# A change to a kernel

A Trainium2 kernel in raw Bass. Each change is traced through the code before it is run; then its result is given, and at the end why.

## The inputs

From the reference program:

~~~python
kernel_name = 'mk_gnn_ffn_d2_gnn_r8_52bdd5'
~~~

The reference program's inputs, by name, type and shape:

~~~text
x: float32 [6250, 256]
src: int32 [200000]
dst: int32 [200000]
edge_type_8: int32 [200000]
L0_gnn_weight: float32 [8, 256, 256]
L0_gnn_h_bias: float32 [256]
L0_gnn_loop_weight: float32 [256, 256]
L0_ffn_W_gat: float32 [256, 16]
L0_ffn_att_src: float32 [4, 4]
L0_ffn_att_dst: float32 [4, 4]
L0_ffn_b_gat: float32 [16]
L0_ffn_ln_gamma: float32 [16]
L0_ffn_ln_beta: float32 [16]
L0_ffn_W1: float32 [4, 256, 512]
L0_ffn_b1: float32 [4, 512]
L0_ffn_W2: float32 [4, 512, 256]
L0_ffn_b2: float32 [4, 256]
L0_ffn_edge_index: int32 [2, 131072]
L1_gnn_W_self: float32 [256, 256]
L1_gnn_W_neigh: float32 [256, 256]
L1_ffn_W_fx: float32 [256, 512]
L1_ffn_b_fx: float32 [512]
L1_ffn_W_x: float32 [256, 512]
L1_ffn_b_x: float32 [512]
L1_ffn_W_slice: float32 [64, 64]
L1_ffn_b_slice: float32 [64]
L1_ffn_W_q: float32 [64, 64]
L1_ffn_W_k: float32 [64, 64]
L1_ffn_W_v: float32 [64, 64]
L1_ffn_W_out: float32 [512, 256]
L1_ffn_b_out: float32 [256]
L1_ffn_temperature: float32 [1, 8, 1, 1]
~~~

## The kernel

This version passes the check below. Parts that the changes do not touch are left out, as marked.

~~~python
from contextlib import ExitStack
import concourse.bass as bass
from concourse import mybir
F32 = mybir.dt.float32
I32 = mybir.dt.int32
BF16 = mybir.dt.bfloat16
ALU = mybir.AluOpType
ACT = mybir.ActivationFunctionType
AX_X = mybir.AxisListType.X
RMAX = bass.bass_isa.ReduceOp.max
P = 128
D = 256
KH = D // P
N = 6250
NW = -(-N // P)
# ... lines 16 to 39 left out
GROUND = -(-GITEMS // P)
GSPACE = 8192
MAIN = -(-(GT * N // GSPACE + NW + 16) // TURN) * TURN
REST = GITEMS - MAIN
TRASH = NW
KEYBIT = 0x40000000
HALFW = 25
STEP = 12
PARTS = 3
DENSE = 6
DWINDOWS = (1, 2, 2, 4, 4, 4)
DSTEPS = (16, 8, 8, 8, 8, 8)
DWIDE = max(DWINDOWS)
LOGD = 14
DTILES = 1 << LOGD - 7
DGROUPS = DTILES // 2
DPARTS = (1 << LOGD) // FLAT
DLOWS = (DENSE << LOGD) // (GROUP * P)
HEADS, EXPERTS = 4, 4
HE = HEADS * EXPERTS
SRCW = HE + HEADS
DSTW = 2 * HEADS
FF = 512
NB = FF // P
ACCW = D + 1
BANK = 512
NOWHERE = 8191
# ... lines 67 to 72 stand in the diff
    body(0, 0)
    body(1, 1)
    with eng.Fori(1, NW // 2) as i:
        body(2 * i, 0)
        body(2 * i + 1, 1)
    body(NW - 1, 0)
def wait_if(eng, sem, value):
    if not isinstance(value, int) or value > 0:
        eng.wait_ge(sem, value)
class Named:
    pass
class Phase(ExitStack):
    def __init__(self, nc):
        super().__init__()
        self.nc, self.sems = nc, []
    def semaphore(self, name):
        self.sems.append(self.nc.alloc_semaphore(name))
        return self.sems[-1]
    def __exit__(self, *raised):
        out = super().__exit__(*raised)
        if raised[0] is None:
            self.nc.clear_and_free_semaphores(self.sems)
            self.nc.all_engine_barrier()
        return out
def stand(eng, sem, value, passed):
    if not isinstance(value, int) or value > 0:
        eng.wait_ge(sem, value)
        eng.sem_inc(passed, 1)
class Chain:
    def __init__(self, eng, sem):
        self.eng, self.sem, self.n = eng, sem, 0
# ... lines 104 to 108 left out
def constants(nc, b, m):
    with Phase(nc) as ctx:
        sem = lambda name: ctx.semaphore(name)
        sb = lambda name, shape, dt=F32: ctx.enter_context(nc.sbuf_tensor(name, shape, dt))
# ... lines 113 to 115 left out
        stored = sem("c_stored")
# ... lines 117 to 262 left out
def row_statistics(nc, b, use, counts=None, shifted=False):
    with Phase(nc) as ctx:
# ... lines 265 to 267 left out
        counted = ctx.semaphore(f"{use}_counted")
        combined = ctx.semaphore(f"{use}_combined")
        rooted = ctx.semaphore(f"{use}_rooted")
# ... lines 271 to 312 left out
    cut = lambda t: t[:, :].rearrange("p (a u b o c) -> p a u b o c", u=2, b=1 << (k - 1 - j), o=2, c=1 << j)
# ... lines 314 to 322 left out
    cut = lambda t: t[:, :].rearrange("p (a o c) -> p a o c", o=2, c=reach)
# ... lines 324 to 342 left out
def relation_table(nc, b, m):
# ... lines 344 to 357 left out
    with Phase(nc) as ctx:
        sem = lambda name: ctx.semaphore(name)
        sb = lambda name, shape, dt=F32: ctx.enter_context(nc.sbuf_tensor(name, shape, dt))
# ... lines 361 to 387 left out
        stored = [sem(f"r_stored{s}") for s in range(2)]
# ... lines 389 to 393 left out
        cleared = sem("r_cleared")
# ... lines 395 to 430 left out
        def _(eng):
# ... lines 432 to 437 left out
            eng.sem_inc(cleared, 1)
            for t in range(EARLY):
                if t >= RING:
                    eng.wait_ge(summed, t - RING + 1)
                    eng.sem_inc(cleared, 1)
# ... lines 443 to 445 left out
        def _(eng):
# ... lines 447 to 537 left out
            def add(g):
# ... lines 539 to 541 left out
                for side, mask in ((0, b.ewithin), (1, b.ebeyond)):
                    window = b.x[:, bass.ds(w + side, 1), :].rearrange("p a c -> p (a c)")
                    count = b.counted[:, bass.ds(w + side, 1)]
                    eng.scalar_tensor_tensor(window, sums[g % 2][:, 0:D], mask[:, g:g + 1], window,
                                             ALU.mult, ALU.add).then_inc(added, 1)
                    eng.scalar_tensor_tensor(count, sums[g % 2][:, D:ACCW], mask[:, g:g + 1], count,
# ... lines 548 to 563 left out
            for t in range(EARLY):
                if t % 2 == 0:
                    wait_if(eng, summed, t - RING + 1)
                    eng.tensor_scalar(onehot[t % RING][:, :], b.ramp[:, 0:P], b.edst[:, t:t + 1], None,
                                      ALU.is_equal).then_inc(matched[0], 1)
# ... lines 569 to 633 left out
        def _(eng):
# ... lines 635 to 649 left out
            def match(t):
                n = t // 2
                wait_if(eng, matched[1], n - 1)
                eng.activation(away[n % 2][:, :], b.ramp[:, 0:P], ACT.Abs, bias=b.edst[:, t:t + 1], scale=-1.0).then_inc(parted, 1)
                wait_if(eng, summed, t - RING + 1)
                eng.wait_ge(parted, n + 1)
                eng.activation(onehot[t % RING][:, :], away[n % 2][:, :], ACT.Relu, bias=b.ones[:, 0:1],
                               scale=-1.0).then_inc(matched[1], 1)
            for w in range(NW):
                if w % RUN >= MINE:
                    eng.activation(b.x[:, w, :], b.x[:, w, :], ACT.Identity, bias=b.shift[:, w:w + 1],
                                   scale=b.rstd[:, w:w + 1]).then_inc(normed[1], 1)
# ... lines 662 to 680 left out
def relation_sums(nc, b, m, table):
    ONEHOTS = BODY
    SUMS = 2
    SLOTS = (3, 11)
# ... lines 685 to 692 left out
    with Phase(nc) as ctx:
        sem = lambda name: ctx.semaphore(name)
        sb = lambda name, shape, dt=F32: ctx.enter_context(nc.sbuf_tensor(name, shape, dt))
# ... lines 696 to 726 left out
        laid = sem("e1_laid")
# ... lines 728 to 731 left out
        cleared = sem("e1_cleared")
# ... lines 733 to 745 left out
        stored = sem("d_stored")
# ... lines 747 to 816 left out
        def _(eng):
# ... lines 818 to 820 left out
            for t in range(TILES):
                if t >= BODY:
                    eng.wait_ge(summed, t - BODY + 1)
                    eng.sem_inc(cleared, 1)
# ... lines 825 to 827 left out
        def _(eng):
# ... lines 829 to 1007 left out
            def add(g):
# ... lines 1009 to 1014 left out
                for side, mask in ((0, b.within), (1, b.beyond)):
                    window = b.accs[:, bass.ds(w + side, 1), :].rearrange("p a c -> p (a c)")
                    eng.scalar_tensor_tensor(window, sums[g % SUMS][:, 0:ACCW], mask[:, n:n + 1], window,
                                             ALU.mult, ALU.add).then_inc(added, 1)
            def lay(c, f):
                eng.wait_ge(flipped, c * FILLS + f + 1)
                wait_if(eng, multiplied, c)
                eng.tensor_copy(turned[:, :, 2 * f * P:2 * (f + 1) * P],
                                turning[:, :].rearrange("p (k n) -> p k n", k=KH)).then_inc(laid, 1)
# ... lines 1024 to 1031 left out
            for t in range(TILES):
                wait_if(eng, summed, t - ONEHOTS + 1)
                eng.tensor_scalar(onehot[t % ONEHOTS][:, :], b.ramp[:, 0:P], b.edst[:, EARLY + t:EARLY + t + 1], None,
                                  ALU.is_equal).then_inc(matched, 1)
# ... lines 1036 to 1046 left out
                if t >= BODY and t % BODY in SLOTS:
# ... lines 1048 to 1053 left out
        def _(eng):
# ... lines 1055 to 1068 left out
            def put(c, f):
                if f < FILLS:
                    wait_if(eng, laid, c * FILLS + f)
# ... lines 1072 to 1077 left out
                if f == FILLS:
                    eng.wait_ge(laid, (c + 1) * FILLS)
# ... lines 1080 to 1103 left out
def neighbour_sums(nc, b, table):
# ... lines 1105 to 1107 left out
    AHEAD = 8
    LATER = 6
# ... lines 1110 to 1122 left out
    with Phase(nc) as ctx:
        sem = lambda name: ctx.semaphore(name)
        sb = lambda name, shape, dt=F32: ctx.enter_context(nc.sbuf_tensor(name, shape, dt))
# ... lines 1126 to 1138 left out
        cleared = sem("e2_cleared")
# ... lines 1140 to 1143 left out
        fetched = [sem(f"e2_fetched{s}") for s in range(AHEAD)]
# ... lines 1145 to 1153 left out
        def _(eng):
            for g in range(GROUPS):
# ... lines 1156 to 1158 left out
                eng.dma_start(loads[:, g % AHEAD, :], table[bass.ds(low, P), :]).then_inc(fetched[g % AHEAD], 16)
            for s in range(AHEAD):
                eng.wait_ge(fetched[s], 16 * (GROUPS // AHEAD))
        @block_ctx.scalar
        def _(eng):
            def mark(g):
                s = g % 2
                wait_if(eng, rowed, g - 1)
                for two in range(2):
                    c = column(2 * g + two)
                    eng.activation(away[s][:, two, :], b.ramp[:, 0:P], ACT.Abs, bias=b.dsrc[:, c:c + 1],
                                   scale=-1.0).then_inc(parted, 1)
                wait_if(eng, tallied, g - MARKS // 2 + 1)
                eng.wait_ge(parted, 2 * (g + 1))
                eng.activation(row[g % (MARKS // 2)][:, :, :], away[s][:, :, :], ACT.Relu, bias=b.ones[:, 0:1],
                               scale=-1.0).then_inc(rowed, 1)
# ... lines 1175 to 1186 left out
        def _(eng):
# ... lines 1188 to 1190 left out
            for t in range(TILES):
                if t >= BODY:
                    eng.wait_ge(summed, t - BODY + 1)
                    eng.sem_inc(cleared, 1)
# ... lines 1195 to 1197 left out
        def _(eng):
            a, k = Chain(eng, added), Chain(eng, taken)
            def add(g):
# ... lines 1201 to 1206 left out
                for side, mask in ((0, b.within), (1, b.beyond)):
                    window = b.accs[:, bass.ds(w + side, 1), 0:D].rearrange("p a c -> p (a c)")
                    a.did(eng.scalar_tensor_tensor(window, sums[g % 2][:, 0:D], mask[:, FROM // GROUP + g:FROM // GROUP + g + 1],
                                                   window, ALU.mult, ALU.add))
            def mark(g):
                wait_if(eng, tallied, g - MARKS // 2 + 1)
                for tile in (2 * g, 2 * g + 1):
                    eng.tensor_scalar(place[tile % MARKS][:, 0:wide(g) * P], rampw[:, 0:wide(g) * P],
                                      b.ddst[:, column(tile):column(tile) + 1], None, ALU.is_equal).then_inc(marked, 1)
# ... lines 1216 to 1226 left out
            for t in range(TILES):
                wait_if(eng, summed, t - ONEHOTS + 1)
                eng.tensor_scalar(onehot[t % ONEHOTS][:, :], b.ramp[:, 0:P], b.edst[:, FROM + t:FROM + t + 1], None,
                                  ALU.is_equal).then_inc(matched, 1)
                for g in groups_at[t]:
                    mark(g)
                    if g % DGROUPS == LATER and g > DGROUPS:
# ... lines 1234 to 1241 left out
        def _(eng):
# ... lines 1243 to 1251 left out
            def inner(g):
# ... lines 1253 to 1260 left out
                eng.wait_ge(fetched[g % AHEAD], 16 * (g // AHEAD + 1))
# ... lines 1262 to 1281 left out
def far_edges(nc, b, table, rows, use, reach, targets):
    with Phase(nc) as ctx:
        sem = lambda name: ctx.semaphore(name)
        sb = lambda name, shape, dt=F32: ctx.enter_context(nc.sbuf_tensor(name, shape, dt))
# ... lines 1286 to 1301 left out
        cleared = sem(f"{use}_cleared")
        passed = sem(f"{use}_passed")
        block = ctx.enter_context(nc.Block())
        @block.gpsimd
        def _(eng):
            far = eng.value_load(reach[0:1, 0:1], min_val=-NP, max_val=NP)
            eng.memset(got[:, D:ACCW], 1.0).then_inc(counted, 1)
            with eng.If(far > P - 1):
                eng.dma_start(edsti[:, :], targets).then_inc(brought, 16)
                with eng.Fori(0, NT) as t:
                    eng.wait_ge(indexed, t + 1)
                    eng.sem_inc(cleared, 1)
                    eng.indirect_dma_start(got[:, 0:D], None, table, bass.IndirectOffsetOnAxis(
                        ap=index[:, 0:1], axis=0)).then_inc(gathered, 16)
                eng.sem_inc(cleared, 1)
        @block.vector
        def _(eng):
            far = eng.value_load(reach[0:1, 0:1], min_val=-NP, max_val=NP)
            with eng.If(far > P - 1):
                eng.wait_ge(brought, 16)
                eng.sem_inc(added, 1)
                with eng.Fori(0, NT) as t:
# ... lines 1324 to 1330 left out
                    stand(eng, prepared, t * 2 + 2, passed)
                    with eng.Fori(0, NW) as w:
# ... lines 1333 to 1336 left out
                        eng.tensor_scalar(onehot[:, :], b.ramp[:, 0:P], shifted[:, 0:1], None,
                                          ALU.is_equal).then_inc(matched, 1)
# ... lines 1339 to 1344 left out
        def _(eng):
            far = eng.value_load(reach[0:1, 0:1], min_val=-NP, max_val=NP)
            eng.wait_ge(counted, 1)
            eng.sem_inc(cleared, 1)
            with eng.If(far > P - 1):
                eng.sem_inc(summed, 1)
                with eng.Fori(0, NT) as t:
                    eng.wait_ge(gathered, 16 * (t + 1))
                    eng.sem_inc(cleared, 1)
# ... lines 1354 to 1357 left out
                eng.sem_inc(cleared, 1)
def add_relations(nc, b, m):
    with Phase(nc) as ctx:
        bias = ctx.enter_context(nc.sbuf_tensor("a_bias", [P, D], F32))
        loaded = ctx.semaphore("a_loaded")
        done = ctx.semaphore("a_done")
        block = ctx.enter_context(nc.Block())
        @block.sync
        def _(eng):
            eng.dma_start(bias[:, :], m["h_bias"].rearrange("(a d) -> a d", a=1).broadcast_to([P, D])).then_inc(loaded, 16)
            eng.wait_ge(loaded, 16)
        @block.vector
        def _(eng):
# ... lines 1371 to 1376 left out
            v.did(eng.tensor_tensor(b.x[:, :, :], b.x[:, :, :],
                                    bias[:, :].unsqueeze(1).broadcast_to([P, NW, D]), ALU.add))
            v.settled()
def attention_inputs(nc, b, m, a):
    WAYS = 4
    AHEAD = 2
    with Phase(nc) as ctx:
        sem = lambda name: ctx.semaphore(name)
        sb = lambda name, shape, dt=F32: ctx.enter_context(nc.sbuf_tensor(name, shape, dt))
        wgat = sb("g_wgat", [P, KH, HE])
        att = sb("g_att", [P, 2, HE])
        xn = [sb(f"g_xn{s}", [P, D]) for s in range(WAYS)]
# ... lines 1389 to 1392 left out
        turned = [ctx.enter_context(nc.psum_tensor(f"g_turned{s}", [P, BANK], F32)) for s in range(WAYS)]
# ... lines 1394 to 1403 left out
        stored = sem("g_stored")
# ... lines 1405 to 1421 left out
        def _(eng):
# ... lines 1423 to 1427 left out
            for w in range(NW):
                wait_if(eng, transposed, w - WAYS + 1)
                eng.tensor_scalar(xn[w % WAYS][:, :], b.x[:, w, :], b.mean[:, w:w + 1], b.rstd[:, w:w + 1],
# ... lines 1431 to 1457 left out
        def _(eng):
            def turn(w):
                eng.wait_ge(normed, w + 1)
                wait_if(eng, copied, w - WAYS + 1)
                for k in range(KH):
                    mm = eng.transpose(turned[w % WAYS][:, k * P:(k + 1) * P], xn[w % WAYS][:, k * P:(k + 1) * P], b.ident[:, :])
# ... lines 1464 to 1478 left out
        def _(eng):
            for w in range(NW):
                eng.wait_ge(transposed, w + 1)
                eng.activation(b.xt[:, :, w * P:(w + 1) * P], turned[w % WAYS][:, 0:D].rearrange("p (k n) -> p k n", k=KH),
                               ACT.Copy).then_inc(copied, 1)
            eng.wait_ge(copied, NW)
def far_peaks(nc, b, a):
    with Phase(nc) as ctx:
        sem = lambda name: ctx.semaphore(name)
        sb = lambda name, shape, dt=F32: ctx.enter_context(nc.sbuf_tensor(name, shape, dt))
# ... lines 1489 to 1496 left out
        masked = sb("q_masked", [P, HEADS, P])
# ... lines 1498 to 1502 left out
        values = sb("q_values", [P, REST, SRCW])
# ... lines 1504 to 1512 left out
        cleared = sem("q_cleared")
        laid = sem("q_laid")
# ... lines 1515 to 1518 left out
        passed = sem("q_passed")
        raising = sem("q_raising")
        kept = sem("q_kept")
        chosen = sem("q_chosen")
        fetched = sem("q_fetched")
# ... lines 1524 to 1535 left out
        def _(eng):
# ... lines 1537 to 1540 left out
            eng.memset(values[:, :, HE:SRCW], 0.0).then_inc(numbered, 1)
            with eng.If(wide > 0):
                with eng.Fori(0, GITEMS) as t:
                    eng.wait_ge(indexed, t + 1)
                    eng.sem_inc(cleared, 1)
# ... lines 1546 to 1548 left out
                eng.sem_inc(cleared, 1)
                eng.dma_start(a.target_rows.rearrange("(w p) c -> p w c", p=P), trows[:, :, :]).then_inc(kept, 16)
                eng.wait_ge(kept, 16)
                with eng.Fori(0, REST) as t:
                    eng.wait_ge(chosen, 2 * t + 2)
                    eng.sem_inc(cleared, 1)
                    eng.indirect_dma_start(got[:, :], None, a.source_rows, bass.IndirectOffsetOnAxis(
                        ap=index[:, 0:1], axis=0)).then_inc(fetched, 16)
                    eng.indirect_dma_start(tgot[:, :], None, a.target_rows, bass.IndirectOffsetOnAxis(
                        ap=tindex[:, 0:1], axis=0)).then_inc(fetched, 16)
                eng.sem_inc(cleared, 1)
            eng.memset(top[0:1, 0:1], 0.0).then_inc(cleared, 1)
        @block.vector
        def _(eng):
            wide = eng.value_load(a.wide[0:1, 0:1], min_val=0, max_val=1)
            eng.wait_ge(numbered, 3)
            with eng.If(wide > 0):
                eng.tensor_copy(a.peak[:, :, :], a.rows[:, :, HE:SRCW]).then_inc(started, 1)
                eng.wait_ge(started, 1)
                with eng.Fori(0, GITEMS) as t:
# ... lines 1569 to 1572 left out
                    for h in range(HEADS + 1):
                        scale = got[:, HE + h:HE + h + 1] if h < HEADS else target[:, 0:1]
                        eng.tensor_scalar(diagonal[:, h, :], b.ident[:, :], scale, None,
                                          ALU.mult).then_inc(laid, 1)
# ... lines 1577 to 1579 left out
                    stand(eng, copied, 2 * (t + 1), passed)
                    with eng.Fori(0, NW) as w:
                        n = (t * NW + w) * STEPS
                        eng.tensor_scalar(match[:, :], across[:, HEADS, :], node[:, bass.ds(w, 1)], None,
                                          ALU.is_equal).then_inc(stepped, 1)
                        eng.wait_ge(stepped, n + 1)
                        eng.tensor_scalar(floor[:, :], match[:, :], 1.0, -LOWEST, ALU.subtract,
                                          ALU.mult).then_inc(stepped, 1)
                        for h in range(HEADS):
                            eng.tensor_tensor(masked[:, h, :], across[:, h, :], match[:, :],
                                              ALU.mult).then_inc(stepped, 1)
                        eng.wait_ge(stepped, n + 2 + HEADS)
                        eng.tensor_tensor(masked[:, :, :], masked[:, :, :],
# ... lines 1593 to 1595 left out
                        eng.tensor_reduce(top[:, :], masked[:, :, :], AX_X, ALU.max).then_inc(stepped, 1)
# ... lines 1597 to 1599 left out
                        stand(eng, stepped, n + 5 + HEADS, passed)
# ... lines 1601 to 1606 left out
                with eng.Fori(0, REST) as t:
                    eng.tensor_copy(index[:, :], a.esrc[:, bass.ds(t + MAIN, 1)]).then_inc(chosen, 1)
                    eng.tensor_scalar(tindex[:, :], a.edst[:, bass.ds(t + MAIN, 1)], float(NP - 1), None,
                                      ALU.min).then_inc(chosen, 1)
                    eng.wait_ge(fetched, 32 * t + 32)
                    eng.tensor_copy(values[:, bass.ds(t, 1), :].rearrange("p a c -> p (a c)"), got[:, :]).then_inc(brought, 1)
                    eng.tensor_copy(points[:, bass.ds(t, 1), :].rearrange("p a c -> p (a c)"), tgot[:, :]).then_inc(brought, 1)
                    stand(eng, brought, 2 * t + 2, passed)
                f = Chain(eng, figured)
                logit = values[:, :, HE:SRCW]
# ... lines 1617 to 1631 left out
                f.did(eng.tensor_tensor(by_head(values[:, :, 0:HE]), by_head(values[:, :, 0:HE]),
# ... lines 1633 to 1637 left out
                with eng.Fori(0, REST) as t:
                    eng.wait_ge(added, t * NW + 1)
                    eng.tensor_copy(current[:, :], values[:, bass.ds(t, 1), :].rearrange("p a c -> p (a c)")).then_inc(current_at, 1)
                    eng.tensor_copy(target[:, :], effective[:, bass.ds(t, 1)]).then_inc(current_at, 1)
                    stand(eng, current_at, 2 * t + 2, passed)
                    with eng.Fori(0, NW) as w:
# ... lines 1644 to 1646 left out
                        eng.tensor_scalar(match[:, :], b.ramp[:, 0:P], shifted[:, 0:1], None,
                                          ALU.is_equal).then_inc(placed, 1)
# ... lines 1649 to 1652 left out
                eng.tensor_copy(masked[:, 0, 0:1], top[:, 0:1]).then_inc(copied, 1)
            eng.sem_inc(ready, 1)
        @block.scalar
        def _(eng):
            eng.wait_ge(ready, 1)
            eng.activation(values[:, :, HE:SRCW], values[:, :, HE:SRCW], ACT.Exp).then_inc(powered, 1)
        @block.tensor
        def _(eng):
            wide = eng.value_load(a.wide[0:1, 0:1], min_val=0, max_val=1)
            with eng.If(wide > 0):
                with eng.Fori(0, GITEMS) as t:
                    eng.wait_ge(laid, (HEADS + 1) * (t + 1))
# ... lines 1665 to 1673 left out
                eng.sem_inc(cleared, 1)
def attention_rows(nc, b, a):
    with Phase(nc) as ctx:
        raised = ctx.enter_context(nc.sbuf_tensor("w_raised", [P, NW, HEADS], F32))
        rest = ctx.enter_context(nc.sbuf_tensor("w_rest", [P, NW, DSTW], F32))
        done = ctx.semaphore("w_done")
# ... lines 1680 to 1705 left out
def edge_items(nc, b, m, a):
    COLS = GROUND * P
    with Phase(nc) as ctx:
        sem = lambda name: ctx.semaphore(name)
        sb = lambda name, shape, dt=F32: ctx.enter_context(nc.sbuf_tensor(name, shape, dt))
# ... lines 1711 to 1716 left out
        passed = sb("i_passed", [P, GROUND, NW])
# ... lines 1718 to 1738 left out
        stored = sem("i_stored")
# ... lines 1740 to 1754 left out
        def _(eng):
# ... lines 1756 to 1767 left out
            step(eng.tensor_tensor(passed[:, :, :], item[:, :].unsqueeze(2).broadcast_to([P, GROUND, NW]),
                                   start[:, :].unsqueeze(1).broadcast_to([P, GROUND, NW]), ALU.is_ge))
            step(eng.tensor_reduce(window[:, :], passed[:, :, :], AX_X, ALU.add))
# ... lines 1771 to 1820 left out
def attention_edges(nc, b, m, a):
# ... lines 1822 to 1827 left out
    with Phase(nc) as ctx:
        sem = lambda name: ctx.semaphore(name)
        sb = lambda name, shape, dt=F32: ctx.enter_context(nc.sbuf_tensor(name, shape, dt))
# ... lines 1831 to 1852 left out
        picked = [ctx.enter_context(nc.psum_tensor(f"t_picked{s}", [P, BANK], F32)) for s in range(2)]
# ... lines 1854 to 1860 left out
        stored = [sem(f"t_stored{s}") for s in range(2)]
        indexed = sem("t_indexed")
        cleared = sem("t_cleared")
# ... lines 1864 to 1891 left out
        first_turn = lambda t, n: isinstance(t, int) and t < n
        last_turn = lambda t, n: isinstance(t, int) and t >= TURNS - n
        @block.sync
        def _(eng):
# ... lines 1896 to 1899 left out
            def store(u, w, e):
                eng.wait_ge(biased, u + 1)
                rows = a.first[e, bass.ds(w * P, PAIR), :].rearrange("(w p) d -> p w d", p=P)
                if isinstance(w, int) and w == NW - 2:
# ... lines 1904 to 1906 left out
            def body(t, s, w, e):
                if not last_turn(t, 2):
                    lay(t + 2, s)
                if isinstance(t, int) and t == UNITS:
# ... lines 1911 to 1913 left out
                elif e is not None and not first_turn(t, 1):
                    store(t - 1, 2 * (PAIRS - 2) if isinstance(w, int) else w - 2, EXPERTS - 1)
# ... lines 1916 to 1927 left out
        def _(eng):
            def body(t, s, w, e):
                eng.wait_ge(indexed, t + 1)
                eng.sem_inc(cleared, 1)
                if not first_turn(t, 2):
                    eng.wait_ge(valued, t - 1)
                    eng.sem_inc(cleared, 1)
# ... lines 1935 to 1939 left out
        def _(eng):
# ... lines 1941 to 1945 left out
            def activate(u, s, e):
                if not first_turn(u, 2):
                    eng.wait_ge(projected, u - 1)
                for g in range(2):
                    eng.wait_ge(multiplied, 2 * u + g + 1)
                    for j in (2 * g, 2 * g + 1):
                        act = eng.activation(hidden[s][:, j, :], raw[g][:, j % 2, :], ACT.Gelu, bias=b1[:, e * NB + j:e * NB + j + 1])
# ... lines 1953 to 1962 left out
        def _(eng):
            def copy(t, s):
                eng.tensor_copy(index[s][:, :], a.esrc[:, bass.ds(TURN * t, TURN)]).then_inc(indexed, 1)
            def match(t, s):
                wait_if(eng, looked, t - 1)
                eng.wait_ge(spread[s], 8 * (t - s) + 16)
                eng.tensor_scalar(pick[s][:, :, :], near[s][:, :, :], a.partition[:, 0:1], None,
                                  ALU.is_equal).then_inc(matched, 1)
            def put(t, s):
                wait_if(eng, summed, t - 1)
                for q in range(TURN):
                    eng.tensor_scalar(place[s][:, q, :], ramp[:, :], a.near[:, bass.ds(TURN * t + q, 1)], None,
                                      ALU.is_equal).then_inc(placed, 1)
            def lift(t, s):
                n = LIFTS * t
                part = lambda c: picked[s][:, 0:TURN * WIDTH].rearrange("p (t c d) -> p t c d", t=TURN, c=PARTS)[:, :, c, :]
# ... lines 1979 to 2010 left out
            def bias(u, s, e):
# ... lines 2012 to 2016 left out
            def body(t, s, w, e):
# ... lines 2018 to 2023 left out
                if e is not None and not first_turn(t, 1) or isinstance(t, int) and t == UNITS:
                    bias(t - 1, 1 - s, e - 1 if e else EXPERTS - 1)
# ... lines 2026 to 2039 left out
        def _(eng):
# ... lines 2041 to 2046 left out
            def look(t, s, column):
                eng.wait_ge(matched, t + 1)
                if not isinstance(t, int) or t >= 2:
                    eng.wait_ge(lifted, LIFTS * t - 2 * LIFTS + 3)
                for q in range(TURN):
                    mm = eng.matmul(picked[s][:, q * WIDTH:(q + 1) * WIDTH], pick[s][:, q, :],
# ... lines 2053 to 2062 left out
            def hide(u, w, e):
                for g in range(2):
                    if not first_turn(u, 1):
                        eng.wait_ge(activated, 2 * u - 1 + g)
                    for j in (2 * g, 2 * g + 1):
                        for k in range(KH):
                            mm = eng.matmul(raw[g][:, j % 2, :], w1[:, e, k, j * P:(j + 1) * P],
                                            b.xt[:, k, bass.ds(w * P, PAIR)], start=(k == 0), stop=(k == KH - 1))
                    mm.then_inc(multiplied, 1)
# ... lines 2072 to 2080 left out
            def body(t, s, w, e):
                if e is not None:
                    hide(t, w, e)
                if not last_turn(t, 1):
                    look(t + 1, 1 - s, columns(t + 1))
                if e is not None and not first_turn(t, 1) or isinstance(t, int) and t == UNITS:
# ... lines 2087 to 2097 left out
def gates(nc, b, m, a):
    with Phase(nc) as ctx:
        sb = lambda name, shape, dt=F32: ctx.enter_context(nc.sbuf_tensor(name, shape, dt))
        sem = lambda name: ctx.semaphore(name)
# ... lines 2102 to 2129 left out
        def _(eng):
# ... lines 2131 to 2164 left out
            step(eng.tensor_tensor(mixed[:, :, :], mixed[:, :, :], wide(stat[:, 3, :]), ALU.mult))
            step(eng.tensor_tensor(mixed[:, :, :], mixed[:, :, :], param(1), ALU.mult))
            step(eng.tensor_tensor(mixed[:, :, :], mixed[:, :, :], param(2), ALU.add))
            step(eng.tensor_reduce(score[:, :, :], mixed[:, :, :].rearrange("p w (h e) -> p w e h", e=EXPERTS),
                                   AX_X, ALU.add))
            step(eng.tensor_scalar(score[:, :, :], score[:, :, :], 1.0 / HEADS, None, ALU.mult))
            n = 0
            for i in range(EXPERTS):
                for j in range(EXPERTS):
                    if i != j:
                        v.did(eng.tensor_tensor(beaten[:, n, :], score[:, :, j], score[:, :, i],
                                                ALU.is_ge if j < i else ALU.is_gt))
                        n += 1
            v.did(eng.tensor_reduce(stat[:, 0, :], score[:, :, :], AX_X, ALU.max))
            v.settled()
            step(eng.tensor_reduce(rank[:, :, :].rearrange("p w e -> p e w"),
                                   beaten[:, :, :].rearrange("p (i j) w -> p i w j", i=EXPERTS), AX_X, ALU.add))
            eng.tensor_tensor(score[:, :, :], score[:, :, :],
                              stat[:, 0, :].unsqueeze(2).broadcast_to([P, NW, EXPERTS]),
                              ALU.subtract).then_inc(asked, 1)
            eng.wait_ge(weighed, 3)
            step(eng.scalar_tensor_tensor(score[:, :, :], rank[:, :, :], 1.5, score[:, :, :], ALU.is_lt, ALU.mult))
            step(eng.tensor_reduce(stat[:, 0, :], score[:, :, :], AX_X, ALU.add))
            step(eng.reciprocal(stat[:, 1, :], stat[:, 0, :]))
            step(eng.tensor_tensor(a.gate[:, :, :], score[:, :, :],
                                   stat[:, 1, :].unsqueeze(2).broadcast_to([P, NW, EXPERTS]), ALU.mult))
# ... lines 2191 to 2196 stand in the diff
        mixed = [ctx.enter_context(nc.psum_tensor(f"m_mixed{s}", [P, BANK], F32)) for s in range(BANKS)]
# ... lines 2198 to 2203 stand in the diff
        first = a.first.rearrange("e (w p) d -> w p e d", p=P)
        @block.sync
# ... lines 2206 to 2211 stand in the diff
        @block.scalar
# ... lines 2213 to 2219 stand in the diff
        def _(eng):
# ... lines 2221 to 2238 stand in the diff
            count(NW - 1)
            eng.wait_ge(counted, NW)
def sparse_table(nc, b, m):
# ... lines 2242 to 2247 stand in the diff
        with eng.Fori(1, NW // WAYS) as i:
            body([(WAYS * i + q, q) for q in range(WAYS)])
        body([(NW - 1, 0)])
    with Phase(nc) as ctx:
        sem = lambda name: ctx.semaphore(name)
        sb = lambda name, shape, dt=F32: ctx.enter_context(nc.sbuf_tensor(name, shape, dt))
        weights = sb("n_weights", [P, KH, 2, D])
        xn = [sb(f"n_xn{s}", [P, D]) for s in range(2)]
        xt = [sb(f"n_xt{s}", [P, KH, P]) for s in range(2)]
# ... lines 2257 to 2263 stand in the diff
        normed = sem("n_normed")
        transposed = sem("n_transposed")
        copied = sem("n_copied")
        multiplied = sem("n_multiplied")
        evacuated = sem("n_evacuated")
        brought = sem("n_brought")
# ... lines 2270 to 2275 stand in the diff
        stored = [sem(f"n_stored{s}") for s in range(WAYS)]
        block = ctx.enter_context(nc.Block())
        table = m["table2"].rearrange("(w p) d -> w p d", p=P)
        @block.sync
        def _(eng):
            for n, source in enumerate((m["W_self"], m["W_neigh"])):
                eng.dma_start(weights[:, :, n, :], source.rearrange("(k p) d -> p k d", p=P)).then_inc(loaded, 16)
            eng.dma_start(b.esrc[:, :], m["src_cols"]).then_inc(brought, 16)
            eng.dma_start(b.edst[:, :], m["scr_edst"]).then_inc(brought, 16)
            eng.dma_start(b.dsrc[:, :], m["scr_dsrc"]).then_inc(brought, 16)
            eng.dma_start(b.ddst[:, :], m["scr_ddst"]).then_inc(brought, 16)
            eng.dma_start(b.dfirst[:, :], m["scr_dfirst"].rearrange("(a g) -> a g", a=1)).then_inc(brought, 16)
            eng.dma_start(b.dwindow[:, :], m["scr_dwindow"].rearrange("(a g) -> a g", a=1)).then_inc(brought, 16)
            eng.dma_start(b.failed[:, :], m["scr_failed"]).then_inc(brought, 16)
            def body(few):
                for w, q in few:
                    eng.wait_ge(chosen, w + 1)
                    eng.dma_start(table[w], sparse[q][:, :]).then_inc(stored[q], 16)
            each_few(eng, body)
            for q in range(WAYS):
                eng.wait_ge(stored[q], 16 * (NW // WAYS + (q == 0)))
            eng.wait_ge(loaded, 32)
# ... lines 2298 to 2308 stand in the diff
            def search(few):
                earlier = lambda w, q: (w - q) * (2 * ROUNDS // WAYS)
                for r in range(ROUNDS):
                    values = lambda q: full[q][:, 1, :] if r == 0 else left[q][:, :]
                    for w, q in few:
                        if r == 0:
                            eng.wait_ge(evacuated, w + 1)
                        stand(eng, picked[q], earlier(w, q) + 2 * r, passed)
# ... lines 2317 to 2329 stand in the diff
                search(here(0))
                search(here(GROUP4))
            pair(0)
            with eng.Fori(1, NW // WAYS) as i:
                pair(i)
            search([(NW - 1, 0)])
            eng.wait_ge(brought, 112)
            eng.tensor_scalar(b.edst[:, 0:DENSE * DTILES], b.edst[:, 0:DENSE * DTILES], 0.0, b.failed[:, 0:1],
                              ALU.mult, ALU.subtract).then_inc(checked, 1)
# ... lines 2339 to 2345 stand in the diff
                eng.wait_ge(normed, w + 1)
                wait_if(eng, copied, w - 1)
                eng.transpose(turned[s][:, 0:P], xn[s][:, 0:P], b.ident[:, :])
                eng.transpose(turned[s][:, P:D], xn[s][:, P:D], b.ident[:, :]).then_inc(transposed, 1)
            def body(w, s):
                if not (isinstance(w, int) and w == NW - 1):
                    turn(w + 1, 1 - s)
                eng.wait_ge(copied, w + 1)
                wait_if(eng, evacuated, w - 1)
                for k in range(KH):
                    mm = eng.matmul(product[s][:, :], xt[s][:, k, :],
                                    weights[:, k, :, :].rearrange("p n d -> p (n d)"),
                                    start=(k == 0), stop=(k == KH - 1))
                mm.then_inc(multiplied, 1)
            eng.wait_ge(loaded, 32)
            turn(0, 0)
            each_window(eng, body)
        @block.scalar
        def _(eng):
            def norm(w):
                wait_if(eng, transposed, w - 1)
                eng.activation(xn[w % 2][:, :], b.x[:, w, :], ACT.Identity, bias=b.shift[:, w:w + 1],
                               scale=b.rstd[:, w:w + 1]).then_inc(normed, 1)
            def copy(w):
                eng.wait_ge(transposed, w + 1)
# ... lines 2371 to 2376 stand in the diff
            for w in range(NW):
                if w + 2 < NW:
# ... lines 2379 to 2389 stand in the diff
        done = ctx.semaphore("d_done")
        block = ctx.enter_context(nc.Block())
        @block.vector
        def _(eng):
            v = Chain(eng, done)
            v.did(eng.reciprocal(share[:, :], b.degree[:, :]))
            v.settled()
            v.did(eng.tensor_tensor(b.acc[:, :, 0:D], b.acc[:, :, 0:D],
                                    share[:, :].unsqueeze(2).broadcast_to([P, NW, D]), ALU.mult))
            v.settled()
            v.did(eng.tensor_tensor(b.x[:, :, :], b.x[:, :, :], b.acc[:, :, 0:D], ALU.add))
            v.settled()
def attention_phase(nc, b, m):
    with Phase(nc) as ctx:
        sb = lambda name, shape, dt=F32: ctx.enter_context(nc.sbuf_tensor(name, shape, dt))
        a = Named()
        a.rows = sb("rows", [P, NW, SRCW])
        a.drows = sb("drows", [P, NW, DSTW])
        a.peak = sb("peak", [P, NW, HEADS])
        a.gate = sb("gate", [P, NW, EXPERTS])
        a.wide = sb("wide", [1, 1], I32)
        a.over = sb("over", [1, 1])
        a.first = nc.dram_tensor("first_outputs", [EXPERTS, NP, D], F32).ap()
        a.source_rows = nc.dram_tensor("source_rows", [NP, SRCW], F32).ap()
        a.target_rows = nc.dram_tensor("target_rows", [NP, DSTW], F32).ap()
        a.near_rows = nc.dram_tensor("near_rows", [GROUND * P, P], BF16).ap()
        with ExitStack() as edges:
# ... lines 2417 to 2423 left out
            with nc.sbuf_tensor("edst_items", [P, GROUND * P], F32) as a.edst:
# ... lines 2425 to 2433 left out
def slice_weights(nc, b, m, f):
    with Phase(nc) as ctx:
        sem = lambda name: ctx.semaphore(name)
        sb = lambda name, shape: ctx.enter_context(nc.sbuf_tensor(name, shape, F32))
# ... lines 2438 to 2444 left out
        bias = ctx.enter_context(nc.psum_tensor("l_bias", [P, BANK], F32))
# ... lines 2446 to 2464 left out
        def _(eng):
# ... lines 2466 to 2476 left out
            v.did(eng.tensor_tensor(f.blogit[:, :].rearrange("p (h g) -> p h g", h=SH),
                                    bias[:, :].rearrange("p (h g) -> p h g", h=SH),
# ... lines 2479 to 2481 left out
        def _(eng):
            eng.wait_ge(loaded, 192)
            for h in range(SH):
# ... lines 2485 to 2487 left out
                eng.matmul(bias[:, h * SG:(h + 1) * SG], bx[:, h:h + 1].broadcast_to([SD, P]), wslice[:, :], start=True, stop=False)
                mm = eng.matmul(bias[:, h * SG:(h + 1) * SG], b.ones[0:1, :], bslice[:, :], start=False, stop=True)
            mm.then_inc(multiplied, 1)
def slice_tokens(nc, b, f):
    XNS = 4
    with Phase(nc) as ctx:
        sem = lambda name: ctx.semaphore(name)
        sb = lambda name, shape: ctx.enter_context(nc.sbuf_tensor(name, shape, F32))
# ... lines 2496 to 2615 left out
def slice_attention(nc, b, f):
    with Phase(nc) as ctx:
        sem = lambda name: ctx.semaphore(name)
        sb = lambda name, shape: ctx.enter_context(nc.sbuf_tensor(name, shape, F32))
# ... lines 2620 to 2691 left out
        def _(eng):
            eng.wait_ge(ve, f.steps[4])
            eng.activation(att[:, :], att[:, :], ACT.Exp, scale=float(SD) ** -0.5).then_inc(ac, 1)
# ... lines 2695 to 2734 left out
def slice_output(nc, b, m, f):
    with Phase(nc) as ctx:
        sem = lambda name: ctx.semaphore(name)
# ... lines 2738 to 2742 left out
        stored = sem("o_stored")
# ... lines 2744 to 2767 left out
        def _(eng):
            def body(w, s):
                eng.wait_ge(added, w + 1)
                if isinstance(w, int) and w == NW - 1:
# ... lines 2772 to 2778 left out
        sb = lambda name, shape: ctx.enter_context(nc.sbuf_tensor(name, shape, F32))
# ... lines 2780 to 2796 left out
def build(nc, m):
# ... lines 2798 to 2815 left out
    with ExitStack() as ctx:
        sb = lambda name, shape, dt=F32: ctx.enter_context(nc.sbuf_tensor(name, shape, dt))
# ... lines 2818 to 2828 left out
        with ExitStack() as inner:
# ... lines 2830 to 2842 left out
            with Phase(nc) as first:
# ... lines 2844 to 2854 left out
                b.weighted = first.semaphore("weighted")
# ... lines 2856 to 2881 left out
def laid_out(i, np):
    pad = NT * P - E
    columns = lambda a: np.ascontiguousarray(a.reshape(-1, P).T)
    rows = lambda a, fill: np.concatenate([a, np.full(pad, fill, a.dtype)])
# ... lines 2886 to 2918 left out
~~~

## The check

Each version is built for the chip and then run in the instruction-level simulator with its race detector on. The run must end, and the outputs must be finite and agree with the reference within bounds. A version can fail by a data race, a semaphore race, a deadlock, NaN or inf, wrong values, a read of memory that it has not written, or a refusal by the build. The simulator fills memory that was never written with NaN and refuses most reads of bytes that still belong to an earlier tile. The race detector takes semaphore waits and drains, with what follows from them, as order. Queue order serves between TensorE's matmuls and transposes, except in the row-tile case below; on another engine it does not order a compute instruction's write after an earlier compute instruction's read, whatever the distance. It also counts as data races, when nothing orders them, two engines on one PSUM bank and 32-partition quadrant, reads included; two matmuls from different row tiles of one tiling mode into one bank and quadrant; and two Pool instructions in which different Q7 cores both read or both write the same 16 partitions, the cores being counted from each operand's start partition. A wait on an engine's compute instruction covers its earlier compute instructions. Most reads of SBUF or PSUM bytes last written under another tensor's name are refused, padding included.

## Change 1, to the kernel above

~~~diff
--- before.py
+++ after.py
@@ -67,6 +67,7 @@
 EPS = 1e-5
 SPREAD = 16.0
 LOWEST = -3.0e38
+TAKEN = -2.0 ** 127
 SH, SD, SG = 8, 64, 64
 INNER = SH * SD
 def each_window(eng, body):
@@ -2191,6 +2192,7 @@
 def blend(nc, b, a):
     SLOTS = 6
     BANKS = 4
+    TURNED = EXPERTS - 1
     with Phase(nc) as ctx:
         outputs = [ctx.enter_context(nc.sbuf_tensor(f"m_outputs{s}", [P, EXPERTS, D], F32)) for s in range(SLOTS)]
         gates = [ctx.enter_context(nc.sbuf_tensor(f"m_gates{s}", [P, EXPERTS, P], F32)) for s in range(BANKS)]
@@ -2198,6 +2200,7 @@
         fetched = [ctx.semaphore(f"m_fetched{s}") for s in range(SLOTS)]
         laid = ctx.semaphore("m_laid")
         summed = ctx.semaphore("m_summed")
+        gated = ctx.semaphore("m_gated")
         blended = ctx.semaphore("m_blended")
         counted = ctx.semaphore("m_counted")
         block = ctx.enter_context(nc.Block())
@@ -2206,6 +2209,7 @@
         def _(eng):
             for w in range(NW):
                 wait_if(eng, summed, w - SLOTS + 1)
+                wait_if(eng, gated, w - SLOTS + 1)
                 eng.dma_start(outputs[w % SLOTS][:, :, :], first[w]).then_inc(fetched[w % SLOTS], 16)
             for s in range(SLOTS):
                 eng.wait_ge(fetched[s], 16 * len(range(s, NW, SLOTS)))
@@ -2213,7 +2217,7 @@
         def _(eng):
             for w in range(NW):
                 wait_if(eng, summed, w - BANKS + 1)
-                for e in range(EXPERTS):
+                for e in range(TURNED):
                     eng.activation(gates[w % BANKS][:, e, :], b.ident[:, :], ACT.Copy,
                                    scale=a.gate[:, w, e:e + 1]).then_inc(laid, 1)
         @block.tensor
@@ -2221,18 +2225,26 @@
             for w in range(NW):
                 wait_if(eng, blended, w - BANKS + 1)
                 eng.wait_ge(fetched[w % SLOTS], 16 * (w // SLOTS + 1))
-                for e in range(EXPERTS):
-                    eng.wait_ge(laid, EXPERTS * w + e + 1)
+                for e in range(TURNED):
+                    eng.wait_ge(laid, TURNED * w + e + 1)
                     mm = eng.matmul(mixed[w % BANKS][:, 0:D], gates[w % BANKS][:, e, :], outputs[w % SLOTS][:, e, :],
-                                    start=(e == 0), stop=(e == EXPERTS - 1))
+                                    start=(e == 0), stop=(e == TURNED - 1))
                 mm.then_inc(summed, 1)
         @block.vector
         def _(eng):
+            def gate(w):
+                eng.wait_ge(fetched[w % SLOTS], 16 * (w // SLOTS + 1))
+                eng.scalar_tensor_tensor(b.x[:, w, :], outputs[w % SLOTS][:, TURNED, :], a.gate[:, w, TURNED:EXPERTS],
+                                         b.x[:, w, :], ALU.mult, ALU.add).then_inc(gated, 1)
             def count(w):
                 eng.wait_ge(blended, w + 1)
                 eng.bn_stats(b.counts[:, w, :], b.x[:, w, :]).then_inc(counted, 1)
+            gate(0)
             for w in range(NW):
+                if w + 1 < NW:
+                    gate(w + 1)
                 eng.wait_ge(summed, w + 1)
+                eng.wait_ge(gated, w + 1)
                 eng.tensor_tensor(b.x[:, w, :], b.x[:, w, :], mixed[w % BANKS][:, 0:D], ALU.add).then_inc(blended, 1)
                 if w > 0:
                     count(w - 1)
@@ -2242,6 +2254,7 @@
     ROUNDS = 32 // 8
     GROUP4 = 4
     WAYS = 2 * GROUP4
+    LATER = WAYS
     assert NW % WAYS == 1 and ROUNDS == GROUP4
     def each_few(eng, body):
         body([(q, q) for q in range(WAYS)])
@@ -2257,7 +2270,9 @@
         full = [sb(f"n_full{s}", [P, 2, D]) for s in range(WAYS)]
         left = [sb(f"n_left{s}", [P, D]) for s in range(WAYS)]
         best = [sb(f"n_best{s}", [P, 8]) for s in range(WAYS)]
+        mask = [sb(f"n_mask{s}", [P, D]) for s in range(WAYS)]
         sparse = [sb(f"n_sparse{s}", [P, D]) for s in range(WAYS)]
+        less = sb("n_less", [P, 1])
         turned = [ctx.enter_context(nc.psum_tensor(f"n_turned{s}", [P, BANK], F32)) for s in range(2)]
         product = [ctx.enter_context(nc.psum_tensor(f"n_product{s}", [P, BANK], F32)) for s in range(2)]
         loaded = sem("n_loaded")
@@ -2270,6 +2285,8 @@
         checked = sem("n_checked")
         picked = [sem(f"n_picked{s}") for s in range(WAYS)]
         passed = sem("n_passed")
+        searched = sem("n_searched")
+        masked = sem("n_masked")
         chosen = sem("n_chosen")
         added = sem("n_added")
         cleared = sem("n_cleared")
@@ -2298,11 +2315,21 @@
             eng.wait_ge(brought, 112)
         @block.gpsimd
         def _(eng):
+            def choose(w):
+                eng.wait_ge(masked, w + 1)
+                wait_if(eng, stored[w % WAYS], 16 * (w // WAYS))
+                eng.tensor_tensor(sparse[w % WAYS][:, :], mask[w % WAYS][:, :], full[w % WAYS][:, 1, :], ALU.mult).then_inc(chosen, 1)
+            eng.memset(less[:, :], -1.0).then_inc(cleared, 1)
             eng.memset(b.accs[:, :, :], 0.0).then_inc(cleared, 1)
             for w in range(NW):
                 eng.wait_ge(evacuated, w + 1)
                 eng.tensor_tensor(b.x[:, w, :], b.x[:, w, :], full[w % WAYS][:, 0, :], ALU.add).then_inc(added, 1)
-            eng.wait_ge(cleared, 1)
+                if w >= LATER:
+                    choose(w - LATER)
+            for w in range(NW - LATER, NW):
+                choose(w)
+            eng.wait_ge(cleared, 2)
+            eng.wait_ge(chosen, NW)
             eng.wait_ge(added, NW)
         @block.vector
         def _(eng):
@@ -2317,13 +2344,12 @@
                         eng.max(best[q][:, :], values(q)).then_inc(picked[q], 1)
                     for w, q in few:
                         stand(eng, picked[q], earlier(w, q) + 2 * r + 1, passed)
-                        eng.match_replace(left[q][:, :], best[q][:, :], values(q), LOWEST).then_inc(picked[q], 1)
+                        if r == 0 and (not isinstance(w, int) or w >= WAYS):
+                            eng.wait_ge(masked, w - WAYS + 1)
+                        eng.match_replace(left[q][:, :], best[q][:, :], values(q), TAKEN).then_inc(picked[q], 1)
                 for w, q in few:
                     eng.wait_ge(picked[q], earlier(w, q) + 2 * ROUNDS)
-                    if not isinstance(w, int) or w >= WAYS:
-                        eng.wait_ge(stored[q], (w - q) * (16 // WAYS))
-                    eng.scalar_tensor_tensor(sparse[q][:, :], left[q][:, :], LOWEST, full[q][:, 1, :],
-                                             ALU.is_equal, ALU.mult).then_inc(chosen, 1)
+                    eng.sem_inc(searched, 1)
             def pair(i):
                 here = lambda low: [(WAYS * i + q, q % WAYS) for q in range(low, low + GROUP4)
                                     if not isinstance(i, int) or WAYS * i + q < NW]
@@ -2339,7 +2365,6 @@
             eng.scalar_tensor_tensor(b.farspan[:, :], b.failed[0:1, 0:1], float(P), b.maxspan[:, :],
                                      ALU.mult, ALU.max).then_inc(checked, 1)
             eng.wait_ge(checked, 2)
-            eng.wait_ge(chosen, NW)
         @block.tensor
         def _(eng):
             def turn(w, s):
@@ -2371,6 +2396,12 @@
                 wait_if(eng, multiplied, w - 1)
                 eng.activation(xt[w % 2][:, :, :].rearrange("p k n -> p (k n)"), turned[w % 2][:, 0:D],
                                ACT.Copy).then_inc(copied, 1)
+            def hide(w):
+                eng.wait_ge(searched, w + 1)
+                wait_if(eng, chosen, w - WAYS + 1)
+                eng.activation(mask[w % WAYS][:, :], left[w % WAYS][:, :], ACT.Relu, bias=less[:, 0:1],
+                               scale=-2.0 ** -126).then_inc(masked, 1)
+            eng.wait_ge(cleared, 1)
             norm(0)
             norm(1)
             copy(0)
@@ -2379,11 +2410,15 @@
                     norm(w + 2)
                 if w + 1 < NW:
                     copy(w + 1)
+                if w >= LATER:
+                    hide(w - LATER)
                 eng.wait_ge(multiplied, w + 1)
                 wait_if(eng, chosen, w - WAYS + 1)
                 wait_if(eng, added, w - WAYS + 1)
                 eng.activation(full[w % WAYS][:, :, :].rearrange("p n d -> p (n d)"), product[w % 2][:, :],
                                ACT.Copy).then_inc(evacuated, 1)
+            for w in range(NW - LATER, NW):
+                hide(w)
 def add_neighbours(nc, b):
     with Phase(nc) as ctx:
         share = ctx.enter_context(nc.sbuf_tensor("d_share", [P, NW], F32))
~~~

### Trace

1. Inventory in diff order.
   - Constants: `TAKEN = -2.0 ** 127` is added.
   - `blend`: `TURNED = 3` and semaphore `gated` are added. Sync gains a wait on `gated`. Scalar and tensor loop over 3 experts instead of 4. Vector gains `gate(w)`, which writes `b.x[:, w, :]` from `outputs[...][:, 3, :]`.
   - `sparse_table` names: `LATER = WAYS` = 8, `mask` (8 tensors of [P, D]), `less` [P, 1], and semaphores `searched` and `masked`.
   - `sparse_table` Pool: `choose(w)` writes `sparse`, a memset fills `less`, and final waits are added.
   - `sparse_table` vector: `match_replace` writes TAKEN. The `sparse` write is removed with its waits on `stored[q]` and, at the end, `chosen`. `sem_inc(searched, 1)` is added.
   - `sparse_table` scalar: `hide(w)` writes `mask`, there is a wait on `cleared`, and a tail loop is added.

2. `blend` counts. NW = 49. Per window, `laid` rises by 3 and the PE waits for `TURNED * w + e + 1`. That is 1, 2, 3 for w = 0 and 145, 146, 147 for w = 48, and 49 * 3 = 147. The matmul group starts at e = 0 and stops at e = 2, so it closes properly.

3. Does a DMA overwrite `outputs` while vector still reads expert 3? At w = 6, slot 0, sync waits for `summed` >= 1 and `gated` >= 1. `gate(0)` supplies the first `gated`. At w = 48, slot 0, the wait is `gated` >= 43, which is `gate(42)`, the slot's previous user. `wait_if(eng, gated, w - SLOTS + 1)` closes it.

4. `fetched` now has another waiter, vector. For w = 6, vector waits for `fetched[0]` >= 32. The third load of slot 0 (w = 12) is issued only after `gated` >= 7, so after `gate(6)`. No different DMA can supply that count.

5. The vector chain on `b.x`. It issues `gate(0)`, `gate(1)`, then waits for `summed` 1 and `gated` 1, and adds `mixed[0]`. The read of `b.x[:, 0, :]` follows the completed `gate(0)`. The last turn issues no further gate and waits for `gated` 49. `bn_stats` of w waits for `blended` w + 1. Can `gate(w+1)` collide with `count(w-1)`? They use different windows, so it cannot. The new instruction has SBUF operands and a [P, 1] scalar `a.gate[:, w, 3:4]`, all fp32, which is legal on vector. Circular waiting does not arise either: `gate(w+1)` needs a load that waits for `gated` w - 4, already issued.

6. Arithmetic of the new mask. A taken entry is -2^127. Scale -2^-126 gives +2, bias -1 gives 1, and Relu gives 1. An ordinary value gives about -1, and Relu gives 0. Both constants are normal fp32. The affine is one fused multiply-add, as the Trainium skill's page "ScalarE: Activation LUTs" states. TAKEN is finite and far below the data, so later `max` rounds behave as with LOWEST.

7. `less` is written by Pool's first memset. Scalar's `eng.wait_ge(cleared, 1)` precedes every `hide`. The second memset also increments `cleared`, but both belong to one engine and a wait on the later covers the earlier, so `less` is written either way.

8. Space: `mask` adds 8 * 1024 = 8192 bytes per partition and `less` is small. The sizes of the held `b` tensors are left out, so a total cannot be formed.

9. Overwrite of `left`: round 0 `match_replace` for w >= 8 waits for `masked` >= w - 7, which is `hide(w-8)`. This covers the scalar read of `left[q]`.

10. Overwrite of `sparse`: `choose(8)` waits for `stored[0]` >= 16, the store of window 0. That store waits for `chosen` >= 1. This replaces the wait removed from vector.

11. Now the new cross-engine chain. Who issues `choose(0)`, and when? The Pool loop is:
   `eng.wait_ge(evacuated, w + 1)`, the add into `b.x`, then `if w >= LATER: choose(w - LATER)`.
   With LATER = 8, the first `choose` is at w = 8 and sits behind `evacuated` >= 9.

12. Who raises `evacuated` to 9? Only scalar's activation into `full[w % WAYS]`, one per window, so the ninth is w = 8. In front of it in program order stand `hide(0)`, `wait_ge(multiplied, 9)`, `wait_if(eng, chosen, w - WAYS + 1)` = `chosen` >= 1, and `added` >= 1.

13. The first trips, by hand. For w = 0..7 the `chosen` wait has value <= 0 and is skipped. Scalar evacuates eight windows, `evacuated` = 8. Pool performs eight adds (`added` = 8) and reaches w = 8, where it stops at `evacuated` >= 9. Vector's `pair(0)` searches windows 0..3 and 4..7, so `searched` = 8. It then stops in `pair(1)` at `evacuated` >= 9. Scalar at w = 8 does `norm(10)`, `copy(9)`, `hide(0)` (`searched` >= 1 holds, `masked` = 1) and then waits for `chosen` >= 1.

14. Could `norm(10)` or `copy(9)` already block? `norm(10)` needs `transposed` >= 9 and `copy(9)` needs `transposed` >= 10 and `multiplied` >= 8. In body 8 the PE runs `turn(9)`, which needs `normed` 10 and `copied` 8, before its matmul. `norm(9)` was issued at scalar's w = 7. So these proceed, and the matmul of w = 8 needs `evacuated` >= 7, which holds.

15. Can anything else raise `chosen`? The old increment was vector's `scalar_tensor_tensor`, and the diff deletes it. The only one left is inside `choose`. The tail loop `for w in range(NW - LATER, NW)` runs only after all 49 loop turns. So scalar needs `choose(0)`, `choose(0)` stands behind Pool's wait for `evacuated` 9, and that increment stands behind scalar's wait. The cycle is closed.

16. Does timing offer a way out? Both waits are blocking in their engine's program, and the values are constants of the unrolled Python loops. With LATER equal to WAYS the requirement is circular on every schedule.

17. Remaining places. `hide(w)` waits for `chosen` >= w - 7 before rewriting `mask`, which is sound on its own. Final waits `chosen` 49 and `cleared` 2 are correct counts but unreachable. Sync waits for `chosen` 1 and also stands still.

18. Weighing: `blend`, the mask arithmetic and the operand rules show no fault in the printed lines. Space cannot be totalled. The scalar/Pool cycle at window 8 of `sparse_table` is certain, so the version is expected to stop there with scalar on `chosen` >= 1 and Pool on `evacuated` >= 9.

Verdict before the run: it deadlocks (chance of passing: 2 in 100).

### Result

The version deadlocked.

~~~text
DeadlockException: Deadlock detected!
simulate(): machine quiescent with 17 timeline(s) still parked — deadlock:
  core 0 I-37045: parked on SemWait { wait: SyncWait { sync_type: semaphore, id: 119, ant_name: Some("n_chosen"), wait_mode: sem_ge_imm, wait_value: Some(1), wait_reg: None }, receive_overhead_ns: 0 }
  core 0 I-37166: parked on SemWait { wait: SyncWait { sync_type: semaphore, id: 105, ant_name: Some("n_evacuated"), wait_mode: sem_ge_imm, wait_value: Some(9), wait_reg: None }, receive_overhead_ns: 35 }
  core 0 I-37602: parked on SemWait { wait: SyncWait { sync_type: semaphore, id: 105, ant_name: Some("n_evacuated"), wait_mode: sem_ge_reg, wait_value: None, wait_reg: Some("DVE_tmp_37598") }, receive_overhead_ns: 11 }
[cut]
~~~

## Trying a fix

Step 15 already closes this cycle. The message parks one timeline on `n_chosen` at 1, the count that scalar needs at window 8 and sync before its first store, and another on `n_evacuated` at 9, which fits Pool before `choose(0)`. `LATER` must be smaller than `WAYS`, so that `choose(w - WAYS)` precedes window w.

~~~diff
--- before.py
+++ after.py
@@ -2255,5 +2255,5 @@
     GROUP4 = 4
     WAYS = 2 * GROUP4
-    LATER = WAYS
+    LATER = WAYS - 1
     assert NW % WAYS == 1 and ROUNDS == GROUP4
     def each_few(eng, body):
~~~

With 7, scalar issues `hide(0)` before evacuating window 7, and Pool runs `choose(0)` after `evacuated` 8, so `chosen` 1 precedes window 8. `hide(w - 7)` needs its search group of four, which ends by window w - 4. The tails cover windows 42 to 48, keeping all totals at 49. No space is added. A fault in left-out lines or a race hidden behind the stop is the remaining risk. Chance of passing: 88 in 100.

The patched version passed the check.

The run confirms that a delay of 7 removes the cycle and that the check finds no fault behind it; the patched version was not run on a chip. The patch cures the fault: the release order itself changes. It gives up one window of the change's eight-window delay between evacuation and `choose`. Both tail loops take their range from `LATER`, so no other place needs mending.

## Why change 1 failed

The deciding rule comes from the code: an engine must not wait for a count that is raised only behind a wait for something this engine issues further down its own program. Before the change vector raised `chosen` for window 0 after its search of windows 0 to 3, with nothing from window 8 in front of it. A chip would hang too (not run). The Trainium skill's page "Debugging Trainium Hangs" lists unsatisfiable semaphore waits among the usual causes.

The trace in hindsight. The forecast was right, and by the real cause. Steps 11 to 13 decided it, and step 15 closed the last exit by finding no other increment of `chosen`.

The vector wait that step 13 placed in `pair(1)` fits the register `DVE_tmp_37598` in a wait on the same semaphore; its value is not printed.

Recounted, and they hold: in step 14, `copy(9)` needs `transposed` 10 and `multiplied` 8, and the matmul of window 8 needs `evacuated` 7.

Step 8 left the space total open because sizes are left out; the version was simulated, so the build had accepted it. The failing run ends inside `sparse_table` and does not test the result of the arithmetic in step 6; the patched version keeps that arithmetic and passed. The trace named no second fault, and the patched version's run showed none.

To carry over. When a step of a ring is handed to another engine and delayed by some turns, compare the delay with the ring depth at the first reuse of a slot: list what stands before the delayed release in its engine's program, and check that none of it needs the production which waits for that release.
